# A change to a kernel

A Trainium2 kernel in raw Bass. Each change is traced through the code before it is run; then its result is given, and at the end why.

## The inputs

From the reference program:

~~~python
kernel_name = 'mk_sandwich_d1_jaxref_r8_2447eb'
_drawn_inputs = setup_inputs
def setup_inputs(seed: int=0):
    np.random.seed(seed)
    _w = jnp.asarray
    def _L0_attn_setup():
        import jax, jax.numpy as jnp
        import numpy as np
        EMBED_DIM = 256
        N_HEADS = 16
        HEAD_DIM = EMBED_DIM // N_HEADS
        B, T = (2, 256)
        def rope(x, pos):
            half = HEAD_DIM // 2
            freqs = 10000.0 ** (-jnp.arange(half, dtype=jnp.float32) / half)
            theta = pos[:, None].astype(jnp.float32) * freqs[None, :]
            sin = jnp.sin(theta)[None, None, :, :]
            cos = jnp.cos(theta)[None, None, :, :]
            x1 = x[..., 0::2]
            x2 = x[..., 1::2]
            return jnp.concatenate([x1 * cos - x2 * sin, x1 * sin + x2 * cos], axis=-1)
        key = jax.random.key(seed)
        k1, k2, k3, k4, k5 = jax.random.split(key, 5)
        bound_qkv = 1.0 / np.sqrt(EMBED_DIM)
        return {'x': jax.random.normal(k1, (B, T, EMBED_DIM), dtype=jnp.float32), 'w_qkv': jax.random.uniform(k2, (3 * EMBED_DIM, EMBED_DIM), minval=-bound_qkv, maxval=bound_qkv), 'b_qkv': jax.random.uniform(k3, (3 * EMBED_DIM,), minval=-bound_qkv, maxval=bound_qkv), 'w_out': jax.random.uniform(k4, (EMBED_DIM, EMBED_DIM), minval=-bound_qkv, maxval=bound_qkv), 'b_out': jax.random.uniform(k5, (EMBED_DIM,), minval=-bound_qkv, maxval=bound_qkv)}
    _L0_attn_in = _L0_attn_setup()
    def _L0_ffn_setup():
        import jax, jax.numpy as jnp
        import numpy as np
        B, S, D, H = (4, 256, 256, 1024)
        def fwht(x):
            orig_shape = x.shape
            n = orig_shape[-1]
            x = x.reshape(-1, n)
            h = 1
            while h < n:
                xb = x.reshape(-1, n // (2 * h), 2, h)
                a = xb[:, :, 0, :]
                b = xb[:, :, 1, :]
                x = jnp.stack([a + b, a - b], axis=2).reshape(-1, n)
                h *= 2
            scale = jnp.asarray(1.0 / np.sqrt(n), dtype=x.dtype)
            return (x * scale).reshape(orig_shape)
        key = jax.random.key(seed)
        kx, k1, k2, k3 = jax.random.split(key, 4)
        x = jax.random.normal(kx, (B, S, D), dtype=jnp.float32)
        W1 = jax.random.normal(k1, (H, D), dtype=jnp.float32) * (1.0 / np.sqrt(D))
        W2 = jax.random.normal(k2, (D, H), dtype=jnp.float32) * (1.0 / np.sqrt(H))
        W3 = jax.random.normal(k3, (H, D), dtype=jnp.float32) * (1.0 / np.sqrt(D))
        return {'x': x, 'W1': W1, 'W2': W2, 'W3': W3}
    _L0_ffn_in = _L0_ffn_setup()
    _d = {'L0_attn_x': _L0_attn_in['x'], 'L0_attn_w_qkv': _L0_attn_in['w_qkv'], 'L0_attn_b_qkv': _L0_attn_in['b_qkv'], 'L0_attn_w_out': _L0_attn_in['w_out'], 'L0_attn_b_out': _L0_attn_in['b_out'], 'L0_ffn_W1': _L0_ffn_in['W1'], 'L0_ffn_W2': _L0_ffn_in['W2'], 'L0_ffn_W3': _L0_ffn_in['W3']}
    _x0 = _d['L0_attn_x']
    _d['L0_attn_x'] = jax.random.normal(jax.random.fold_in(jax.random.key(seed), 1), (4, 512, 256), dtype=_x0.dtype)
    del _x0
    return _d
def setup_inputs(seed=0):
    import zlib
    import numpy as np
    out = dict(_drawn_inputs(seed))
    spreads = {}
    factors = {}
    for name, (base, spread) in spreads.items():
        noise = np.random.default_rng([zlib.crc32(name.encode()), seed]).standard_normal(out[name].shape)
        drawn = base * np.exp(spread * noise) if base else spread * noise
        out[name] = jnp.asarray(drawn.astype(out[name].dtype))
    for name, factor in factors.items():
        out[name] = (out[name] * factor).astype(out[name].dtype)
    return out
~~~

## The kernel

This version passes the check below. Parts that the changes do not touch are left out, as marked.

~~~python
from contextlib import ExitStack
import concourse.bass as bass
from concourse import mybir
F32 = mybir.dt.float32
F32R = mybir.dt.float32r
BF16 = mybir.dt.bfloat16
ALU = mybir.AluOpType
ACT = mybir.ActivationFunctionType
AX = mybir.AxisListType
BATCHES, TOKENS, DIM, HIDDEN, HEADS = 4, 512, 256, 1024, 16
HEAD = DIM // HEADS
P = 128
TILES = TOKENS // P
CH = DIM // P
HCH = HIDDEN // P
PAIRS = HEADS // 2
# ... lines 17 to 19 left out
X_BANK = [0, 1, 2, 5]
H_BANK = [6, 5, 4, 5]
N_BANK = [5, 7, 5, 7]
# ... lines 23 to 26 left out
HEAD_ROWS = 3 * HEAD
QK_ROWS = 2 * HEAD_ROWS
MAX_ROWS = 2 * HEADS
KEY_COL = [0, 512, 1024, 896]
P_COLS = 1280
# ... lines 32 to 45 left out
SCORE_NO = [sum(u[0] == "scores" for u in UNITS[:n]) for n in range(len(UNITS))]
# ... lines 47 to 56 left out
MIX = {
    "PE": """q0 o0 o1 n0 o2 o3 n1 y0 b0 n2 y1 n3 y2 q1 b1 r0 q2 y3 b2 r1 q3 r2 i0 i0 i0 b3 i0 i0 i0 H0
        r3 H1 i0 i0 i0 u0 H2 u1 i0 i0 i0 H3 u4 u5 u2 u3""".split(),
    "ACT": """S n0 n1 q0 n2 n3 b0 q1 r0 b1 q2 b2 r1 q3 r2 b3 N0 N1 H0 N2 r3 H1 H2 N3 H3 u3""".split(),
    "DVE": """o0 d0 o1 d1 l0 o2 o3 d2 d3 s0 l1 l2 c0 s1 v0 l3 s2 r0 R0 c1 R1 t0 r1 w0 s3 v1 c2 t1 R2 r2
        t2 R3 w1 c3 r3 L0 L1 t3 L2 L3""".split(),
# ... lines 63 to 71 stand in the diff
    "PE": """o0 o1 n0 n1 o2 y0 n2 o3 y1 n3 y2 i0 y3 H0 H1 i0 u0 H2 u1 u4 H3 u2 u3 u5""".split(),
    "ACT": """S n0 n1 n2 n3 N0 N1 H0 N2 H1 N3 H2 H3 u3""".split(),
    "DVE": """o0 o1 d0 d1 l0 o2 l1 d2 s0 o3 d3 l2 s1 v0 l3 s2 R0 R1 s3 v1 w0 R2 R3 w1 L0 L1 L2 L3""".split(),
    "POOL": """v0 v1 w0 w1""".split(),
# ... lines 76 to 111 left out
        for half in (0, 2):
# ... lines 113 to 125 left out
        at = out.index(("gate", a, 0))
# ... lines 127 to 133 left out
            at += 1 if later > 0 else -1
        out.insert(at, ("gate", a, 0))
    return out
PROBS = 10
# ... lines 138 to 145 stand in the diff
EARLY_SEND = (False, False)
NORMS = {"x": range(4), "y0": range(2), "y1": range(2, 4), "h0": range(2), "h1": range(2, 4),
         "z0": range(2), "z1": range(2, 4)}
VARIANCE_STEPS = {n: 2 * len(r) + 1 for n, r in NORMS.items()}
LN_STEPS = {n: steps + (n[0] == "h") for n, steps in VARIANCE_STEPS.items()}
def layer_kernel(nc, x, w_qkv, b_qkv, w_out, b_out, w1, w3, w2, rope, hadamard, eye, mask, selector, out):
    ctx = ExitStack()
    with ctx:
# ... lines 154 to 158 left out
        wo_s = sb("wo_s", [P, 2, CH, DIM], F32R)
        w1_s = sb("w1_s", [P, 2, CH, HIDDEN], F32R)
        w3_s = sb("w3_s", [P, 2, CH, HIDDEN], F32R)
        w2_s = sb("w2_s", [P, 2, HCH, DIM], F32R)
        bias_s = sb("bias_s", [P, 4 * DIM], F32R)
# ... lines 164 to 168 left out
        q_t = sb("q_t", [P, PAIRS, TOKENS], F32R)
        k_t = sb("k_t", [P, HEADS, TOKENS], F32R)
        xt = q_t[:, 0:4, :].rearrange("p (s c) t -> p s c t", s=2)
        v_t = sb("v_t", [P, TILES, HEADS, 2 * HEAD])
        def arena(name, words):
            start = nc.sbuf_base
            sb(name, [P, words])
            def place(tensor, shape, dt=F32, word=0):
                words_used = 1
                for n in shape[1:]:
                    words_used *= n
                assert word + words_used // (2 if dt == BF16 else 1) <= words
                return nc.alloc_sbuf_tensor_at(tensor, shape, dt, offset=start + 4 * word)
            return place
        place = arena("attend_arena", PROBS * P_COLS)
        probs = place("probs", [P, PROBS, P_COLS])
        qk_s = place("qk_s", [P, 2, 4, TOKENS], F32R)
# ... lines 186 to 190 left out
        raw_bias = place("raw_bias", [P, 4 * DIM], word=9216)[:, :]
        bias_h = place("bias_h", [P, 4 * DIM], F32R, word=10240)[:, :]
        raw_wqkv = place("raw_wqkv", [P, CH * 3 * DIM], word=6656)[:, :]
        raw_wo = place("raw_wo", [P, CH * DIM], word=8192)[:, :]
        had = place("had", [P, P], word=11264)[:, :]
        had_s = place("had_s", [P, P], F32R, word=11264 + P)
# ... lines 197 to 201 left out
        place = arena("turned_arena", 2 * CH * TOKENS)
        xt2 = place("xt2", [P, 2, CH, TOKENS], F32R)
        raw_w1 = place("raw_w1", [P, CH * HIDDEN])[:, :]
# ... lines 205 to 209 left out
        raw_w3 = xy[:, :, :, :].rearrange("p a b c -> p (a b c)")
# ... lines 211 to 224 left out
        ps = ctx.enter_context(nc.psum_tensor("ps", [P, 8, 512], F32))
# ... lines 226 to 236 left out
        S = {n: sem("s_" + n) for n in names}
# ... lines 238 to 240 left out
        def triple(eng, o, lhs, rhs, first, last, skip=False):
            for n, (i, j) in enumerate(((0, 0), (0, 1), (1, 0))):
                ins = eng.matmul(o, lhs(i), rhs(j), start=first and n == 0, stop=last and n == 2,
# ... lines 244 to 246 left out
        def _(sp):
            def load_x(b):
                xv = x[bass.ds(b * TOKENS, TOKENS), :].rearrange("(t p) d -> p t d", p=P)
                sp.dma_start(xa[:, :, :], xv).then_inc(S["x_in"], 16)
            def load_xr(b):
                xv = x[bass.ds(b * TOKENS, TOKENS), :].rearrange("(t p) d -> p t d", p=P)
                sp.dma_start(xr, xv).then_inc(S["xr_in"], 16)
            def pack_qk(b, early_send):
                def halves(half):
                    return slice(half * TOKENS // 2, (half + 1) * TOKENS // 2)
                def send(half):
                    done = S["scratch_in" if half == 0 else "scratch_in_late"]
                    c = halves(half)
                    rows = scratch.rearrange("s (c a) e p j t -> (a e p) (s c) j t", c=CH)
                    def store_rows(part, blocks, term):
                        sp.dma_start(rows[:, blocks, term, c], qk_s[:, part, blocks, c].bitcast(F32)).then_inc(done, 16)
                    sp.wait_ge(S["qk_h"], b * TILES + (half + 1) * TILES // 2)
                    store_rows(0, slice(0, 2 * CH), 0)
                    store_rows(0, slice(CH, 2 * CH), 2)
                    store_rows(0, slice(0, CH), 1)
                    sp.wait_ge(S["qk_l"], b * TILES + (half + 1) * TILES // 2)
                    store_rows(1, slice(CH, 2 * CH), 1)
# ... lines 269 to 275 stand in the diff
                                     scratch[1, :, e, :, :, c].rearrange("a p j t -> (p j) a t"))\
                          .then_inc(S["qk_in" if half == 0 else "qk_in_late"], 16)
                def fetch_q(half):
                    c = halves(half)
                    sp.dma_start(q_words[0:QK_ROWS, :, c], scratch[0, :, :, :, :, c].rearrange("a e p j t -> (e p j) a t"))\
                      .then_inc(S["qk_in" if half == 0 else "qk_in_late"], 16)
# ... lines 282 to 290 stand in the diff
                else:
                    fetch_q(0)
                    send(1)
                fetch_k(1)
                fetch_q(1)
            def store(b):
                for half in range(2):
                    tiles = slice(2 * half, 2 * half + 2)
                    sp.wait_ge(S["final"], b * TILES + 2 * half + 2)
                    ov = out[bass.ds(b * TOKENS + half * (TOKENS // 2), TOKENS // 2), :].rearrange("(t p) d -> p t d", p=P)
                    sp.dma_start(ov, y[:, tiles, :]).then_inc(S["out_sent"], 16)
            load_x(0)
            sp.dma_start(sel[QK_ROWS:P, :], selector).then_inc(S["selector_in"], 16)
            sp.dma_start(raw_wqkv.rearrange("p (c n) -> p c n", c=CH),
                         w_qkv.rearrange("(c p) n -> p c n", p=P)).then_inc(S["w_qkv_in"], 16)
            sp.dma_start(ident[:, :], eye).then_inc(S["eye_in"], 16)
            sp.dma_start(raw_bias[:, 0:3 * DIM], b_qkv.partition_broadcast(P)).then_inc(S["bias_in"], 16)
            sp.dma_start(raw_bias[:, 3 * DIM:], b_out.partition_broadcast(P)).then_inc(S["bias_in"], 16)
            sp.dma_start(had, hadamard).then_inc(S["const_in"], 16)
            sp.dma_start(raw_w2.rearrange("p (c n) -> p c n", c=HCH),
                         w2.rearrange("(c p) n -> p c n", p=P)).then_inc(S["w2_in"], 16)
            sp.dma_start(rope_t[:, :, :, :].rearrange("p t a b -> p t (a b)"),
                         rope.rearrange("(t p) a -> p t a", p=P)).then_inc(S["const_in"], 16)
            sp.dma_start(mask_f, mask).then_inc(S["const_in"], 16)
            for w, raw in ((w_out, raw_wo), (w1, raw_w1), (w3, raw_w3)):
# ... lines 316 to 322 stand in the diff
            pack_qk(1, EARLY_SEND[1])
            for b in range(1, BATCHES - 1):
                load_x(b + 1)
                store(b - 1)
                sp.wait_ge(S["out_sent"], b * 32)
                load_xr(b)
                pack_qk(b + 1, EARLY_SEND[1])
            store(BATCHES - 2)
            sp.wait_ge(S["out_sent"], (BATCHES - 1) * 32)
            load_xr(BATCHES - 1)
            store(BATCHES - 1)
            sp.wait_ge(S["out_sent"], 32 * BATCHES)
        @block.tensor
        def _(pe):
            def turn_x(b, t):
                pe.wait_ge(S["norm_x"], b * TILES + t + 1)
                for c in range(CH):
                    ins = pe.transpose(ps[:, X_BANK[t], c * P:c * P + P], xa[:, t, c * P:c * P + P], ident[:, :])
                ins.then_inc(S["turned_x"], 1)
            def qkv(b, t):
                pe.wait_ge(S["xt_l"], b * TILES + t + 1)
                if t >= 2:
                    pe.wait_ge(S["qk_copied"], b * TILES + t - 1)
# ... lines 346 to 348 left out
                if b == 0 and t == 0:
                    pe.wait_ge(S["sixty_made"], 1)
                    pe.wait_ge(S["bias_s"], 1)
# ... lines 352 to 354 left out
            def values_product(b, t):
# ... lines 356 to 362 left out
                pe.matmul(ps[:, 2, 0:DIM], sixty_fourth[:, :], bias_s[:, 2 * DIM:3 * DIM], start=False, stop=True)\
                  .then_inc(S["v_done"], 1)
            def turn_qk(b, t):
                pe.wait_ge(S["rotated"], b * TILES + t + 1)
                if t >= 1:
                    pe.wait_ge(S["qk_l"], b * TILES + t)
                for c in range(4):
                    ins = pe.transpose(ps[:, 7, c * P:c * P + P], rot[:, t % 2, c * P:c * P + P], ident[:, :])
                ins.then_inc(S["turned_qk"], 1)
# ... lines 372 to 379 stand in the diff
                        pe.wait_ge(S["placed_act"], PICKS // 2)
                        pe.wait_ge(S["placed_dve"], PICKS // 2)
                    else:
                        pe.wait_ge(S["qk_in_late"], b * 48)
                if before:
                    if UNITS[before[-1]][0] == "turn":
                        pe.wait_ge(S["rows_in"], 2 * (b * N_TURNS + UNITS[before[-1]][1] + 1))
                    else:
                        pe.wait_ge(S["maxed"], b * N_SCORES + SCORE_NO[before[-1]] + 1)
# ... lines 389 to 401 left out
                for i, h in enumerate(heads):
                    ins = pe.matmul(o[:, i * keys:(i + 1) * keys], q_t[0:QK_ROWS, h // 2, qt * P:qt * P + P],
                                    k_t[0:QK_ROWS, h, 0:keys], start=(i == 0), stop=(i == len(heads) - 1),
                                    skip_group_check=True)
                ins.then_inc(S["scored"], 1)
            def score_t(b, h):
                if h >= 2:
                    pe.wait_ge(S["exp_done"], b * HEADS + h - 1)
                for kt in range(TILES):
                    col = 3 * (h % 2) * 512 + KEY_COL[kt]
                    n = TOKENS - kt * P
                    ins = pe.matmul(ps[:, col // 512, col % 512:col % 512 + n], k_t[:, h, kt * P:kt * P + P],
                                    q_t[:, h // 2, kt * P:TOKENS], start=(kt != 3), stop=(kt != 1), skip_group_check=True)
                ins.then_inc(S["st_done"], 1)
            def values(b, g, kt):
# ... lines 417 to 424 left out
                for j in range(4):
                    h = 4 * g + j
                    ins = pe.matmul(ps[32 * j:32 * j + 32, 6 + g % 2, kt * P:TOKENS], v_t[:, kt, h, :],
                                    probs[:, h % PROBS, KEY_COL[kt]:KEY_COL[kt] + TOKENS - kt * P],
                                    start=(kt == 0), stop=(kt == TILES - 1), skip_group_check=True)
                if kt == TILES - 1:
                    ins.then_inc(S["pv_done"], 1)
# ... lines 432 to 451 left out
            def turn_o(b, t):
# ... lines 453 to 456 left out
                for g in range(GROUPS):
                    ins = pe.transpose(ps[:, 3 + t % 2, g * P:g * P + P], o_t[:, g, t * P:t * P + P], ident[:, :])
                ins.then_inc(S["turned_o"], 1)
            def turn_n(b, t):
# ... lines 461 to 463 left out
                for c in range(CH):
                    ins = pe.transpose(ps[:, N_BANK[t], c * P:c * P + P], y[:, t, c * P:c * P + P], ident[:, :])
                ins.then_inc(S["turned_n"], 1)
            def out_product(b, t):
# ... lines 468 to 473 left out
                for c in range(CH):
                    triple(pe, o, lambda s: xt2[:, s, c, t * P:t * P + P],
                           lambda s: wo_s[:, s, c, :], c == 0 and t % 2 == 0, False, skip=True)
                pe.matmul(o, sixty_fourth[:, :], bias_s[:, 3 * DIM:4 * DIM], start=False, stop=t % 2 == 1,
                          skip_group_check=True).then_inc(S["y_done"], 1)
            def turn_h(b, t):
# ... lines 480 to 484 left out
                for c in range(CH):
                    ins = pe.transpose(ps[:, H_BANK[t], c * P:c * P + P], y[:, t, c * P:c * P + P], ident[:, :])
                ins.then_inc(S["turned_h"], 1)
            def idle_products(count):
                for _ in range(count):
                    pe.matmul(ps[:, 3, :], wqkv_s[:, 0, 0, 0:P], wqkv_s[:, 0, 1, 0:512], start=True, stop=True)
            def ahead_of(order, m, kind):
                return [int(n[1]) for n in order[:order.index(m)] if n[0] == kind]
# ... lines 493 to 498 stand in the diff
                        pe.wait_ge(S["qk_l"], (b + 1) * TILES + len(ahead_of(order, m, "r")))
                    if m[0] == "i":
                        pe.wait_ge(S["normed"], b * TILES + TILES)
                        idle_products(2)
                    elif m[0] == "q":
                        qkv(b + 1, t)
                    elif m[0] == "b":
                        values_product(b + 1, t)
                    elif m[0] == "r":
                        turn_qk(b + 1, t)
                    elif m[0] == "o":
                        turn_o(b, t)
                    elif m[0] == "n":
                        turn_n(b, t)
                    elif m[0] == "y":
                        out_product(b, t)
                    elif m[0] == "H":
                        turn_h(b, t)
                    elif m[0] == "u":
                        up(b, t // 4, t % 4)
            def up(b, a, i):
                half, n = i // 2, i % 2
                if a == 0 and n == 0:
                    pe.wait_ge(S["xt2_l"], b * TILES + 2 * half + 2)
                if a == 1 and i == 0:
                    pe.wait_ge(S["normed"], b * TILES + TILES)
                if i < 2 and a < 2 and b < BATCHES - 1:
                    pe.wait_ge(S["qk_copied" if a == 0 else "v_copied"], (b + 2) * TILES)
# ... lines 527 to 530 left out
                for k in range(CH):
                    ins = triple(pe, ps[:, up_bank(b, a) + n, c], lambda s: w[:, s, k, a * P:a * P + P],
                                 lambda s: xt2[:, s, k, c], k == 0 and half == 0, k == CH - 1 and half == 1, skip=True)
                if i == 3:
                    ins.then_inc(S["up_done"], 1)
            def down(b, a, t):
                if b == BATCHES - 1 and a == HCH - 1:
                    pe.wait_ge(S["low_piece"], t // 2 + 1)
                elif t == 0:
                    pe.wait_ge(S["hid_l"], b * HCH + a + 1)
                if a == 0 and t == 2 and b < BATCHES - 1:
                    pe.wait_ge(S["qk_l"], (b + 2) * TILES)
                ins = triple(pe, ps[:, 6 + t // 2, (t % 2) * DIM:(t % 2) * DIM + DIM],
                             lambda s: hid_s[:, a % 2, s, t * P:t * P + P], lambda s: w2_s[:, s, a, :],
                             a == 0 and t % 2 == 0, a == HCH - 1 and t % 2 == 1, skip=True)
                if a == HCH - 1 and t == TILES // 2 - 1:
                    ins.then_inc(S["down_half"], 1)
                if t == TILES - 1:
                    ins.then_inc(S["down_done"], 1)
            def feed_forward(b, steps):
                for kind, n, i in steps:
                    if kind == "up" and (n, i) not in AHEAD:
                        up(b, n, i)
                    elif kind == "down":
# ... lines 555 to 567 stand in the diff
                        columns = [t[:, pair % 4, :] for t in choose_q]
                    else:
                        head = 2 * (n - PAIRS // 2) + i
# ... lines 571 to 578 stand in the diff
                pe.wait_ge(S["had_made"], 1)
                pe.wait_ge(S["w2_l"], 2)
                for c in (2 * piece, 2 * piece + 1):
                    for part in range(2):
                        ins = pe.matmul(ps[:, c // 2, (c % 2) * DIM:(c % 2) * DIM + DIM], had_s[:, :],
                                        w2_s[:, part, c, :], start=(c % 2 == 0 and part == 0),
                                        stop=(c % 2 == 1 and part == 1), skip_group_check=True)
                ins.then_inc(S["transformed"], 1)
            pe.wait_ge(S["zeroed"], 2)
            for n in range(14):
                pe.matmul(bank(7), k_t[0:QK_ROWS, 0, 0:P], k_t[0:QK_ROWS, 1, :], start=True, stop=True, skip_group_check=True)
            pe.wait_ge(S["eye_in"], 16)
            for t in range(TILES):
                turn_x(0, t)
            pe.wait_ge(S["wqkv_l"], 2)
            mix(-1, FIRST_MIX["PE"])
# ... lines 595 to 601 stand in the diff
                for piece in range(4):
                    if n == FIRST_W2_PARTS["transform"][piece]:
                        pe.wait_ge(S["v_copied"], TILES)
                        transform(piece)
# ... lines 606 to 608 left out
            for b in range(BATCHES - 1):
                attend(b, True)
                if b == 0:
                    pe.wait_ge(S["wo_l"], 1)
                    pe.wait_ge(S["out_bias"], 2)
# ... lines 614 to 616 left out
                mix(b, MIX["PE"])
# ... lines 618 to 622 left out
        def _(act):
            def high(b, t, turned, src, dst, done):
                act.wait_ge(S[turned], b * TILES + t + 1)
                act.activation(dst, src, ACT.Copy).then_inc(S[done], 1)
# ... lines 627 to 632 left out
            def copy_qk(b, t):
# ... lines 634 to 637 left out
                act.activation(qk_b[:, t % 2, :], bank(t % 2), ACT.Copy).then_inc(S["qk_copied"], 1)
            def copy_v(b, t):
                act.wait_ge(S["v_done"], b * TILES + t + 1)
# ... lines 641 to 658 left out
            def hid_high(b, a):
                if b == BATCHES - 1 and a == HCH - 1:
                    act.wait_ge(S["down_done"], b * HCH + a - 1)
                    for half in range(2):
                        c = slice(half * TOKENS // 2, (half + 1) * TOKENS // 2)
                        act.wait_ge(S["gate_piece"], half + 1)
                        act.activation(hid_s[:, a % 2, 0, c], gate[:, a % 2, c], ACT.Copy).then_inc(S["high_piece"], 1)
# ... lines 666 to 669 left out
                act.activation(hid_s[:, a % 2, 0, :], gate[:, a % 2, :], ACT.Copy).then_inc(S["hid_h"], 1)
            def score_unit(b, n, banks):
                kind, turn, heads = UNITS[n]
                if kind == "turn":
                    qt, first, stop = TURNS[turn]
                    act.wait_ge(S["max_turned"], b * N_TURNS + turn + 1)
                    for pairs in (slice(first // 2, first // 2 + 1), slice(first // 2 + 1, stop // 2)):
                        act.activation(q_t[QK_ROWS:P, pairs, qt * P:qt * P + P],
                                       ps[0:MAX_ROWS, banks[n], 0:P].unsqueeze(1)
                                       .broadcast_to([MAX_ROWS, pairs.stop - pairs.start, P]),
                                       ACT.Copy).then_inc(S["rows_in"], 1)
                    return
                turn = turn_of(UNITS[n])
                if turn is not None:
                    qt, first, stop = TURNS[turn]
                    act.wait_ge(S["maxed"], b * N_SCORES + SCORE_NO[n] + 1)
                    if qt >= 2:
                        act.wait_ge(S["max_turned"], b * N_TURNS + (qt - 1 if first == 0 else turn))
                    act.activation(max_s[:, qt % 2, 0, first:stop], maxima[:, qt % 2, first:stop], ACT.Copy)\
                       .then_inc(S["max_h"], 1)
# ... lines 690 to 696 stand in the diff
                    elif m[0] == "r":
                        qk_high(b + 1, t)
                    elif m[0] == "n":
                        high(b, t, "turned_n", two(ps[:, N_BANK[t], 0:DIM]), xt2[:, 0, :, t * P:t * P + P], "on_h")
                    elif m[0] == "N":
                        act.wait_ge(S["ln_h%d" % (t // 2)], b + 1)
                        act.activation(y[:, t, :], xr[:, t, :], ACT.Identity, scale=rstd["h"][:, t:t + 1],
                                       bias=shift["h"][:, t:t + 1]).then_inc(S["norm_h"], 1)
                    elif m == "S":
                        act.activation(spare[:, :], minus_half[:, 0:1], ACT.Silu)
                    elif m[0] == "H":
                        high(b, t, "turned_h", two(ps[:, H_BANK[t], 0:DIM]), xt2[:, 0, :, t * P:t * P + P], "xt2_h")
                    elif m == "u3":
                        silu(b, 0)
            def feed_forward(b, steps):
                for kind, n, i in steps:
                    if kind == "up" and i == 3:
                        silu(b, n)
                    elif kind == "gate":
                        hid_high(b, n)
                        if n == HCH - 1 and b < BATCHES - 1:
                            act.activation(spare[:, :], minus_half[:, 0:1], ACT.Exp)
                    elif kind == "unit":
# ... lines 720 to 730 stand in the diff
                act.activation(k_t[QK_ROWS:P, h, :], sel[QK_ROWS:P, h].unsqueeze(2).broadcast_to([MAX_ROWS, 4, TOKENS]),
                               ACT.Copy).then_inc(S["made_sel"], 1)
            act.wait_ge(S["selector_in"], 16)
# ... lines 734 to 736 left out
            split(wqkv_s, raw_wqkv)
            for t in range(TILES):
                xt_high(0, t)
            act.wait_ge(S["bias_in"], 32)
            act.activation(bias_h[:, 0:3 * DIM], raw_bias[:, 0:3 * DIM], ACT.Copy).then_inc(S["bias_h"], 1)
            act.activation(bias_s[0:P // 2, 0:3 * DIM], raw_bias[0:P // 2, 0:3 * DIM], ACT.Copy).then_inc(S["bias_s"], 1)
# ... lines 743 to 756 stand in the diff
                        select(part)
                if n == FIRST_W2_PARTS["split"]:
                    act.wait_ge(S["w2_turned"], 3)
                    act.activation(w2_s[:, 0, :, :].rearrange("p c n -> p (c n)"), mixed_w2, ACT.Copy).then_inc(S["w2_h"], 1)
                for piece in range(4):
                    if n == FIRST_W2_PARTS["words"][piece]:
                        act.wait_ge(S["transformed"], piece + 1)
                        act.activation(raw_w2[:, piece * 512:piece * 512 + 512], bank(piece), ACT.Copy, scale=W2_SCALE)\
                           .then_inc(S["transformed_words"], 1)
                if n == FIRST_W2_PARTS["high"]:
                    act.wait_ge(S["transformed_words"], 4)
                    act.activation(w2_s[:, 0, :, :].rearrange("p c n -> p (c n)"), raw_w2, ACT.Copy)\
# ... lines 769 to 784 left out
        def _(pool):
# ... lines 786 to 801 left out
            def rope_products(b, t):
                pool.wait_ge(S["qk_copied"], b * TILES + t + 1)
# ... lines 804 to 808 left out
                for e in range(2):
                    ins = pool.tensor_tensor(o[:, :, e, :], src[:, :, 1 - e, :],
                                             tab[:, 1, e, :].unsqueeze(1).broadcast_to([P, 2 * HEADS, HALF]), ALU.mult)
                ins.then_inc(S["roped_s"], 1)
            def hid_low(b, a):
                pool.wait_ge(S["hid_h"], b * HCH + a + 1)
                pool.tensor_tensor(hid_s[:, a % 2, 1, :], gate[:, a % 2, :], hid_s[:, a % 2, 0, :].bitcast(F32),
                                   ALU.subtract).then_inc(S["hid_l"], 1)
            def max_low(b, n):
                turn = turn_of(UNITS[n])
                if turn is not None:
                    qt, first, stop = TURNS[turn]
                    pool.wait_ge(S["max_h"], b * N_TURNS + turn + 1)
                    pool.tensor_tensor(max_s[:, qt % 2, 1, first:stop], maxima[:, qt % 2, first:stop],
                                       max_s[:, qt % 2, 0, first:stop].bitcast(F32), ALU.subtract).then_inc(S["max_l"], 1)
# ... lines 824 to 833 left out
            def iteration(b, order, steps):
# ... lines 835 to 841 left out
                for m in order["POOL"]:
                    if m[0] == "e":
                        rope_products(b + 1, int(m[1]))
                    elif m[0] in "vw":
                        root(b, {"v": "y", "w": "h"}[m[0]] + m[1])
                        shift_of(b, {"v": "y", "w": "h"}[m[0]] + m[1])
                for kind, n, i in steps:
                    if kind == "gate" and b < BATCHES - 1:
                        hid_low(b, n)
                    elif kind == "unit":
                        max_low(b + 1, n)
                    elif kind == "ln_z":
# ... lines 854 to 856 left out
                        elif i == 1:
                            shift_of(b, "z0")
                            shift_of(b, "z1")
            def butterflies(n):
                src, dst = (raw_w2, mixed_w2) if n % 2 == 0 else (mixed_w2, raw_w2)
# ... lines 862 to 867 stand in the diff
                a, o = (w.rearrange("p (u e n) -> p u e n", e=2, n=DIM << n) for w in (src, dst))
                pool.tensor_tensor(o[:, :, 0, :], a[:, :, 0, :], a[:, :, 1, :], ALU.add)
                pool.tensor_tensor(o[:, :, 1, :], a[:, :, 0, :], a[:, :, 1, :], ALU.subtract).then_inc(S["w2_turned"], 1)
            def w2_low(half):
                rows = slice(half * HCH // 2, (half + 1) * HCH // 2)
                words = slice(half * HCH * DIM // 2, (half + 1) * HCH * DIM // 2)
                pool.wait_ge(S["w2_h"], 1)
                pool.tensor_tensor(w2_s[:, 1, rows, :].rearrange("p c n -> p (c n)"), mixed_w2[:, words],
                                   w2_s[:, 0, rows, :].rearrange("p c n -> p (c n)").bitcast(F32), ALU.subtract)\
# ... lines 877 to 880 left out
            pool.memset(k_t[0:QK_ROWS, 0:HEADS // 2, :].bitcast(F32), 0.0).then_inc(S["zeroed"], 1)
# ... lines 882 to 887 left out
            for part, terms_q, terms_k in ((0, (0, 1), (0, 2)), (1, (2,), (1,))):
                for j in terms_q:
                    to = choose_q[part].rearrange("p a (e w j) -> p a e w j", e=2, j=3)[:, :, :, :, j]
                    for e in range(2):
                        pool.tensor_copy(to[:, :, e, :], rows[:, :, e, :])
                for j in terms_k:
                    to = choose_k[part].rearrange("p a (u w j) -> p a u w j", u=3, j=3)[:, :, :, :, j]
                    for e in range(2):
                        ins = pool.tensor_copy(to[:, :, 2 * e, :], rows[:, :, e, :])
            ins.then_inc(S["picks_made"], 1)
            pool.wait_ge(S["split_h"], 1)
            pool.tensor_tensor(wqkv_s[:, 1, 1, :], raw_wqkv[:, 3 * DIM:6 * DIM], wqkv_s[:, 0, 1, :].bitcast(F32), ALU.subtract)\
                .then_inc(S["wqkv_l"], 1)
            pool.wait_ge(S["const_in"], 48)
# ... lines 902 to 914 left out
        def _(dve):
# ... lines 916 to 926 left out
            def low(b, t, ready, src, h, dst, done):
                dve.wait_ge(S[ready], b * TILES + t + 1)
                dve.tensor_tensor(dst, src, h.bitcast(F32), ALU.subtract).then_inc(S[done], 1)
# ... lines 930 to 937 left out
            def rope_cos(b, t):
                dve.wait_ge(S["qk_copied"], b * TILES + t + 1)
# ... lines 940 to 949 left out
            def score_unit(b, n, banks):
# ... lines 951 to 959 left out
                for i, h in enumerate(heads):
                    ins = dve.tensor_tensor_reduce(masked_scores[:, SCORE_NO[n] % 2, i * keys:(i + 1) * keys], ps[:, banks[n], i * keys:(i + 1) * keys],
                                                   mask_row[:, TOKENS - keys:], 1.0, -3e38, ALU.add, ALU.max,
                                                   maxima[:, qt % 2, h:h + 1])
                ins.then_inc(S["maxed"], 1)
# ... lines 965 to 967 left out
            def norm_x(b):
                dve.wait_ge(S["ln_x"], b + 1)
                for t in range(TILES):
                    dve.tensor_scalar(xa[:, t, :], xa[:, t, :], rstd["x"][:, t:t + 1], shift["x"][:, t:t + 1],
                                      ALU.mult, ALU.subtract).then_inc(S["norm_x"], 1)
# ... lines 973 to 984 left out
            def projected(t):
                return ps[:, Y_BANK[t // 2], (t % 2) * DIM:(t % 2) * DIM + DIM]
            def mix(b, order):
# ... lines 988 to 994 stand in the diff
                    elif m[0] == "t":
                        qk_low(b + 1, t)
                    elif m[0] == "o":
                        sums(b, t)
                    elif m[0] == "d":
                        quotient(b, t)
                    elif m[0] == "v":
                        variance(b, "y" + m[1])
                    elif m[0] == "w":
                        dve.wait_ge(S["resid"], b * TILES + 2 * t + 2)
                        tile_stats("h" + m[1], 2 * t + 1, xr[:, 2 * t + 1, :])
                        variance(b, "h" + m[1])
                    elif m[0] == "l":
                        low(b, t, "on_h", two(ps[:, N_BANK[t], 0:DIM]), xt2[:, 0, :, c], xt2[:, 1, :, c], "on_l")
                    elif m[0] == "s":
                        dve.wait_ge(S["y_done"], b * TILES + t + 1)
                        tile_stats("y%d" % (t // 2), t, projected(t))
                    elif m[0] == "R":
                        dve.wait_ge(S["root_y%d" % (t // 2)], b + 1)
                        dve.scalar_tensor_tensor(out=xr[:, t, :], in0=projected(t), scalar=rstd["y"][:, t:t + 1],
                                                 in1=xr[:, t, :], op0=ALU.mult, op1=ALU.add).then_inc(S["resid"], 1)
                        if t % 2:
                            dve.wait_ge(S["resid"], b * TILES + t)
                            tile_stats("h%d" % (t // 2), t - 1, xr[:, t - 1, :])
                    elif m[0] == "L":
                        low(b, t, "xt2_h", two(ps[:, H_BANK[t], 0:DIM]), xt2[:, 0, :, c], xt2[:, 1, :, c], "xt2_l")
            def hid_low(b, a):
                dve.wait_ge(S["hid_h"], b * HCH + a + 1)
                dve.tensor_tensor(hid_s[:, a % 2, 1, :], gate[:, a % 2, :], hid_s[:, a % 2, 0, :].bitcast(F32),
                                  ALU.subtract).then_inc(S["hid_l"], 1)
            def last_gate(b, a):
                halves = [slice(half * TOKENS // 2, (half + 1) * TOKENS // 2) for half in range(2)]
                for half, c in enumerate(halves):
                    dve.wait_ge(S["silu_piece"], half + 1)
                    dve.tensor_tensor(gate[:, a % 2, c], gate[:, a % 2, c], ps[:, up_bank(b, a) + 1, c], ALU.mult)\
                       .then_inc(S["gate_piece"], 1)
                for half, c in enumerate(halves):
                    dve.wait_ge(S["high_piece"], half + 1)
                    dve.tensor_tensor(hid_s[:, a % 2, 1, c], gate[:, a % 2, c], hid_s[:, a % 2, 0, c].bitcast(F32),
                                      ALU.subtract).then_inc(S["low_piece"], 1)
# ... lines 1035 to 1069 left out
            def bias_low(words, n, done):
                dve.wait_ge(S["bias_h"], n)
                dve.tensor_tensor(bias_s[P // 2:P, words], raw_bias[P // 2:P, words], bias_h[P // 2:P, words].bitcast(F32),
                                  ALU.subtract).then_inc(S[done], 1)
            def split(w, raw, ready, n, done):
                dve.wait_ge(S[ready], n)
                dve.tensor_tensor(w[:, 1, :, :].rearrange("p c n -> p (c n)"), raw,
                                  w[:, 0, :, :].rearrange("p c n -> p (c n)").bitcast(F32), ALU.subtract)\
                   .then_inc(S[done], 1)
            def iteration(b, order, steps):
                if order is MIX:
                    layer_x(b + 1)
                if b == 0:
                    split(w2_s, raw_w2, "transformed_h", 1, "transformed_l")
                    for n in TAIL_UNITS:
                        score_unit(b, n, FIRST_UNIT_BANKS)
                    dve.wait_ge(S["picked"], PICKS)
                    split(w3_s, raw_w3, "split_h", 4, "w3_l")
# ... lines 1088 to 1091 left out
                if b == 0:
                    split(w1_s, raw_w1, "split_h", 3, "w1_l")
                copy_o(b, 1)
                copy_o(b, 2)
                if order is MIX:
                    for t in range(TILES):
                        xt_low(b + 1, t)
# ... lines 1099 to 1109 stand in the diff
            norm_x(0)
            dve.wait_ge(S["split_h"], 1)
            dve.tensor_tensor(wqkv_s[:, 1, 0, :], raw_wqkv[:, 0:3 * DIM], wqkv_s[:, 0, 0, :].bitcast(F32), ALU.subtract)\
               .then_inc(S["wqkv_l"], 1)
# ... lines 1114 to 1130 stand in the diff
            for b in range(BATCHES - 1):
                iteration(b, MIX, STEPS)
            iteration(BATCHES - 1, MIX_LAST, STEPS_LAST)
def kernel(**inputs):
# ... lines 1135 to 1138 left out
    g = {k.split("L0_")[1]: np.asarray(v) for k, v in inputs.items()}
    order = np.arange(3 * DIM).reshape(3, HEADS, HALF, 2)
    order = np.concatenate([order[:2].transpose(0, 1, 3, 2).reshape(-1), order[2].reshape(-1)])
    theta = np.arange(TOKENS, dtype=np.float32)[:, None] * (
        np.float32(10000.0) ** (-np.arange(HALF, dtype=np.float32) / np.float32(HALF)))[None, :]
    cos, sin = np.cos(theta), np.sin(theta)
    had = np.array([[1.0]], np.float32)
    while had.shape[0] < P:
        had = np.block([[had, had], [had, -had]]).astype(np.float32)
# ... lines 1148 to 1170 left out
~~~

## The check

Each version is built for the chip and then run in the instruction-level simulator with its race detector on. The run must end, and the outputs must be finite and agree with the reference within bounds. A version can fail by a data race, a semaphore race, a deadlock, NaN or inf, wrong values, a read of memory that it has not written, or a refusal by the build. The simulator fills memory that was never written with NaN and refuses most reads of bytes that still belong to an earlier tile.

## Change 1, to the kernel above

~~~diff
--- before.py
+++ after.py
@@ -63,9 +63,9 @@
     "POOL": """e0 v0 e1 e2 v1 w0 e3 w1""".split(),
 }
 FIRST_MIX = {
-    "PE": """q0 q1 q2 r0 r1 b0 q3 b1 r2 b2 b3 r3""".split(),
-    "ACT": """q0 q1 q2 r0 r1 q3 b0 b1 b2 r2 b3 r3""".split(),
-    "DVE": """c0 r0 c1 c2 t0 r1 t1 r2 c3 r3 t2 t3""".split(),
+    "PE": """q0 q1 q2 r0 r1 p0 b0 q3 p1 b1 p2 r2 b2 p3 b3 r3 p4 p5""".split(),
+    "ACT": """q0 q1 q2 r0 r1 q3 b0 p0 b1 b2 r2 p2 b3 r3 p4""".split(),
+    "DVE": """c0 r0 c1 c2 t0 r1 t1 r2 p1 c3 r3 t2 p3 t3 p5""".split(),
     "POOL": """e0 e1 e2 e3""".split(),
 }
 MIX_LAST = {
@@ -138,8 +138,12 @@
 def up_bank(b, a):
     return 2 * (a % (3 if b == BATCHES - 1 else 2))
 FIRST_SELECTOR = {2: 27, 3: 38}
-PICKS = 12
-PICKS_BEFORE = [0, 0, 0, 7, 8, 9, 10, 11, 11, 11, 11, 11]
+PICK_ORDER = [(0, n) for n in (4, 5, 6, 7, 0, 1, 8, 9, 2, 10, 11, 3)] + [(1, n) for n in range(12)]
+PICKS = len(PICK_ORDER)
+PICK_BANK = [3, 4, 5, 6, 3, 4, 0, 1, 2, 0, 1, 2] + [n % 4 for n in range(12)]
+PICKS_BEFORE = [0, 0, 0, 0, 0, 0, 2, 2, 2, 3, 3, 3, 4, 4, 5, 7, 8, 9, 10, 11, 11, 11, 11, 11]
+EARLY_PICKS = sum(m[0] == 'p' for m in FIRST_MIX['PE'])
+FIRST_WEIGHTS = {'wo': 2, 'w1': 5, 'w3': 8}
 BUTTERFLIES_BEFORE = [0, 3, 4]
 FIRST_W2_PARTS = {'split': 10, 'transform': [22, 25, 26, 29], 'words': [23, 31, 31, 32], 'high': 34}
 ROOT_AFTER = 9
@@ -269,7 +273,7 @@
                     store_rows(1, slice(0, CH), 2)
                 def fetch_k(half):
                     c = halves(half)
-                    sp.wait_ge(S["scratch_in" if half == 0 else "scratch_in_late"], (b + 1 - half) * 80)
+                    sp.wait_ge(S["scratch_in" if half == 0 else "scratch_in_late"], b * 80)
                     for e in range(2):
                         dst = k_words[HEAD_ROWS * e:HEAD_ROWS * e + HEAD_ROWS, :, c]
                         sp.dma_start(dst.rearrange("p (a e) t -> p e a t", e=2)[:, e, :, :],
@@ -282,9 +286,6 @@
                 send(0)
                 fetch_k(0)
                 sp.wait_ge(S["v_done"], b * TILES + TILES)
-                if b == 0:
-                    fetch_q(0)
-                    return
                 if early_send:
                     send(1)
                     fetch_q(0)
@@ -316,7 +317,7 @@
                 sp.dma_start(raw.rearrange("p (c n) -> p c n", c=CH), w.rearrange("(c p) n -> p c n", p=P))\
                   .then_inc(S["w_in"], 16)
             sp.wait_ge(S["zeroed"], 2)
-            pack_qk(0, EARLY_SEND[0])
+            sp.wait_ge(S["v_done"], TILES)
             load_x(1)
             sp.wait_ge(S["w3_l"], 1)
             load_xr(0)
@@ -372,8 +373,13 @@
             def score_unit(b, n, banks):
                 kind, qt, heads = UNITS[n]
                 before = [i for i in range(n) if banks[i] == banks[n]]
+                if n == 0 and b:
+                    pe.wait_ge(S["qk_in"], b * 48)
+                if b == 0 and n < 4:
+                    placed = [PICK_ORDER[p][0] == 0 and PICKS_BEFORE[p] <= n for p in range(PICKS)]
+                    pe.wait_ge(S["placed_act"], sum(placed[0::2]))
+                    pe.wait_ge(S["placed_dve"], sum(placed[1::2]))
                 if n == 0:
-                    pe.wait_ge(S["qk_in"], (b + 1) * 48)
                     pe.wait_ge(S["qk_l"], b * TILES + TILES)
                 if kind == "scores" and qt == TILES // 2 and heads[0] == 0:
                     if b == 0:
@@ -493,6 +499,8 @@
             def mix(b, order):
                 for m in order:
                     t = int(m[1]) if m[1:].isdigit() else 0
+                    if m[0] == "p":
+                        pick(t)
                     if m[0] == "r" and [n for n in ahead_of(order, m, "n") if N_BANK[n] == 7]:
                         pe.wait_ge(S["on_l"], b * TILES + max(n for n in ahead_of(order, m, "n") if N_BANK[n] == 7) + 1)
                     if m[0] == "n" and N_BANK[t] == 7 and ahead_of(order, m, "r"):
@@ -555,13 +563,18 @@
                         down(b, n, i)
                     elif kind == "unit":
                         score_unit(b + 1, n, UNIT_BANKS)
-            def pick(n):
-                if n == 0:
+            def pick(p):
+                half, n = PICK_ORDER[p]
+                tokens = slice(half * TOKENS // 2, (half + 1) * TOKENS // 2)
+                if p == 0:
                     pe.wait_ge(S["picks_made"], 1)
-                    pe.wait_ge(S["qk_l"], TILES)
+                pe.wait_ge(S["qk_l"], (half + 1) * TILES // 2)
+                if PICK_BANK[p] < 3:
+                    pe.wait_ge(S["qk_copied"], TILES)
                     pe.wait_ge(S["v_copied"], TILES)
-                if n >= 4:
-                    pe.wait_ge(S["placed_act" if n % 2 == 0 else "placed_dve"], (n - 4) // 2 + 1)
+                before = [i for i in range(p) if PICK_BANK[i] == PICK_BANK[p]]
+                if before:
+                    pe.wait_ge(S["placed_act" if before[-1] % 2 == 0 else "placed_dve"], before[-1] // 2 + 1)
                 for i in range(2):
                     if n < PAIRS // 2:
                         pair, chunk = 2 * n + i, (2 * n + i) // 4
@@ -571,8 +584,8 @@
                         chunk = CH + head // 8
                         columns = [t[:, head // 2 % 4, HEAD_ROWS * i:HEAD_ROWS * i + QK_ROWS] for t in choose_k]
                     for part in range(2):
-                        ins = pe.matmul(ps[0:QK_ROWS, n % 4, i * DIM:i * DIM + DIM], columns[part],
-                                        qk_s[:, part, chunk, TOKENS // 2:TOKENS], start=(i == 0 and part == 0),
+                        ins = pe.matmul(ps[0:QK_ROWS, PICK_BANK[p], i * DIM:i * DIM + DIM], columns[part],
+                                        qk_s[:, part, chunk, tokens], start=(i == 0 and part == 0),
                                         stop=(i == 1 and part == 1), skip_group_check=True)
                 ins.then_inc(S["picked"], 1)
             def transform(piece):
@@ -595,7 +608,7 @@
             pe.wait_ge(S["eyes_made"], 1)
             idle_products(IDLE_FIRST)
             for n in range(N_UNITS):
-                for p in range(PICKS):
+                for p in range(EARLY_PICKS, PICKS):
                     if PICKS_BEFORE[p] == n:
                         pick(p)
                 score_unit(0, n, FIRST_UNIT_BANKS)
@@ -690,7 +703,9 @@
             def mix(b, order):
                 for m in order:
                     t = int(m[1]) if m[1:].isdigit() else 0
-                    if m[0] == "q":
+                    if m[0] == "p":
+                        place(t)
+                    elif m[0] == "q":
                         copy_qk(b + 1, t)
                     elif m[0] == "b":
                         copy_v(b + 1, t)
@@ -720,11 +735,15 @@
                         score_unit(b + 1, n, UNIT_BANKS)
             def split(w, raw):
                 act.activation(w[:, 0, :, :].rearrange("p c n -> p (c n)"), raw, ACT.Copy).then_inc(S["split_h"], 1)
-            def place(n):
-                act.wait_ge(S["picked"], n + 1)
-                to = (q_t[0:QK_ROWS, 2 * n:2 * n + 2, TOKENS // 2:TOKENS] if n < PAIRS // 2 else
-                      k_t[0:QK_ROWS, 2 * n - PAIRS:2 * n - PAIRS + 2, TOKENS // 2:TOKENS])
-                act.activation(to, ps[0:QK_ROWS, n % 4, :].rearrange("p (a t) -> p a t", a=2), ACT.Copy)\
+            def place(p):
+                half, n = PICK_ORDER[p]
+                tokens = slice(half * TOKENS // 2, (half + 1) * TOKENS // 2)
+                act.wait_ge(S["picked"], p + 1)
+                if n < PAIRS // 2:
+                    act.wait_ge(S["v_done"], TILES)
+                to = (q_t[0:QK_ROWS, 2 * n:2 * n + 2, tokens] if n < PAIRS // 2 else
+                      k_t[0:QK_ROWS, 2 * n - PAIRS:2 * n - PAIRS + 2, tokens])
+                act.activation(to, ps[0:QK_ROWS, PICK_BANK[p], :].rearrange("p (a t) -> p a t", a=2), ACT.Copy)\
                    .then_inc(S["placed_act"], 1)
             def select(n):
                 h = slice(4 * n, 4 * n + 4)
@@ -743,14 +762,18 @@
             mix(-1, FIRST_MIX["ACT"])
             act.activation(bias_h[:, 3 * DIM:], raw_bias[:, 3 * DIM:], ACT.Copy).then_inc(S["bias_h"], 1)
             act.activation(bias_s[0:P // 2, 3 * DIM:], raw_bias[0:P // 2, 3 * DIM:], ACT.Copy).then_inc(S["out_bias"], 1)
+            act.activation(had_s[:, :], had, ACT.Copy).then_inc(S["had_made"], 1)
             act.wait_ge(S["w_in"], 48)
-            split(wo_s, raw_wo)
-            split(w1_s, raw_w1)
-            split(w3_s, raw_w3)
             for n in range(N_UNITS):
-                for p in range(0, PICKS, 2):
+                for p in range(EARLY_PICKS + EARLY_PICKS % 2, PICKS, 2):
                     if PICKS_BEFORE[p] == n:
                         place(p)
+                if n == FIRST_WEIGHTS["wo"]:
+                    split(wo_s, raw_wo)
+                if n == FIRST_WEIGHTS["w1"]:
+                    split(w1_s, raw_w1)
+                if n == FIRST_WEIGHTS["w3"]:
+                    split(w3_s, raw_w3)
                 score_unit(0, n, FIRST_UNIT_BANKS)
                 for part, unit in FIRST_SELECTOR.items():
                     if unit == n:
@@ -862,6 +885,14 @@
                 if n == 0:
                     pool.wait_ge(S["w2_in"], 16)
                     pool.wait_ge(S["wqkv_l"], 2)
+                    pool.wait_ge(S["bias_h"], 2)
+                    pool.tensor_tensor(bias_s[P // 2:P, 3 * DIM:], raw_bias[P // 2:P, 3 * DIM:],
+                                       bias_h[P // 2:P, 3 * DIM:].bitcast(F32), ALU.subtract).then_inc(S["out_bias"], 1)
+                    pool.wait_ge(S["out_bias"], 2)
+                    pool.wait_ge(S["split_h"], 2)
+                    pool.tensor_tensor(wo_s[:, 1, :, :].rearrange("p c n -> p (c n)"), raw_wo,
+                                       wo_s[:, 0, :, :].rearrange("p c n -> p (c n)").bitcast(F32), ALU.subtract)\
+                        .then_inc(S["wo_l"], 1)
                     pool.wait_ge(S["wo_l"], 1)
                 else:
                     pool.wait_ge(S["w2_turned"], n)
@@ -988,7 +1019,9 @@
                 for m in order:
                     t = int(m[1]) if m[1:].isdigit() else 0
                     c = slice(t * P, t * P + P)
-                    if m[0] == "c":
+                    if m[0] == "p":
+                        place(t)
+                    elif m[0] == "c":
                         rope_cos(b + 1, t)
                     elif m[0] == "r":
                         rotate(b + 1, t)
@@ -1099,11 +1132,15 @@
                 copy_o(b, 3)
                 mix(b, order["DVE"])
                 feed_forward(b, vector_steps(steps))
-            def place(n):
-                dve.wait_ge(S["picked"], n + 1)
-                to = (q_t[0:QK_ROWS, 2 * n:2 * n + 2, TOKENS // 2:TOKENS] if n < PAIRS // 2 else
-                      k_t[0:QK_ROWS, 2 * n - PAIRS:2 * n - PAIRS + 2, TOKENS // 2:TOKENS])
-                dve.tensor_copy(to, ps[0:QK_ROWS, n % 4, :].rearrange("p (a t) -> p a t", a=2)).then_inc(S["placed_dve"], 1)
+            def place(p):
+                half, n = PICK_ORDER[p]
+                tokens = slice(half * TOKENS // 2, (half + 1) * TOKENS // 2)
+                dve.wait_ge(S["picked"], p + 1)
+                if n < PAIRS // 2:
+                    dve.wait_ge(S["v_done"], TILES)
+                to = (q_t[0:QK_ROWS, 2 * n:2 * n + 2, tokens] if n < PAIRS // 2 else
+                      k_t[0:QK_ROWS, 2 * n - PAIRS:2 * n - PAIRS + 2, tokens])
+                dve.tensor_copy(to, ps[0:QK_ROWS, PICK_BANK[p], :].rearrange("p (a t) -> p a t", a=2)).then_inc(S["placed_dve"], 1)
             dve.memset(k_t[0:QK_ROWS, HEADS // 2:HEADS, :].bitcast(F32), 0.0).then_inc(S["zeroed"], 1)
             dve.memset(v_t[:, :, :, HEAD:2 * HEAD], 1.0).then_inc(S["ones_made"], 1)
             layer_x(0)
@@ -1114,17 +1151,14 @@
             for t in range(TILES):
                 xt_low(0, t)
             bias_low(slice(0, 3 * DIM), 1, "bias_l")
-            dve.wait_ge(S["const_in"], 48)
-            mix(-1, FIRST_MIX["DVE"])
-            split(wo_s, raw_wo, "split_h", 2, "wo_l")
             dve.tensor_copy(ident_r[:, :], ident[:, :]).then_inc(S["eyes_made"], 1)
             dve.memset(mask_row[:, 0:TOKENS - P], 0.0).then_inc(S["mask_made"], 1)
+            dve.wait_ge(S["const_in"], 48)
             dve.tensor_copy(mask_row[:, TOKENS - P:], mask_f).then_inc(S["mask_made"], 1)
-            bias_low(slice(3 * DIM, 4 * DIM), 2, "out_bias")
-            dve.tensor_copy(had_s[:, :], had).then_inc(S["had_made"], 1)
+            mix(-1, FIRST_MIX["DVE"])
             dve.wait_ge(S["mask_made"], 2)
             for n in range(N_UNITS):
-                for p in range(1, PICKS, 2):
+                for p in range(EARLY_PICKS + 1 - EARLY_PICKS % 2, PICKS, 2):
                     if PICKS_BEFORE[p] == n:
                         place(p)
                 score_unit(0, n, FIRST_UNIT_BANKS)
~~~

### Trace

1. The diff, in order.
   - FIRST_MIX gains picks p0 to p5.
   - PICK_ORDER has 24 entries (half, n). PICK_BANK, EARLY_PICKS (6) and FIRST_WEIGHTS are new, and PICKS_BEFORE now has 24 entries.
   - fetch_k waits for `b * 80`. The b == 0 branch and `pack_qk(0, ...)` go, and SP waits `v_done` instead.
   - PE score_unit waits `qk_in` only for b > 0, and `placed_*` for b == 0.
   - PE mix dispatches picks. pick takes half, bank and waits from tables. The unit loop starts at p = 6.
   - ACT and DVE place follow the same tables. ACT makes had_s and spreads the weight splits over units 2, 5 and 8.
   - Pool butterflies(0) makes the output-bias low half and `wo_s` low.
   - The DVE preamble moves ident_r and mask_row ahead of mix, and drops the wo split, the out_bias low half and had_s.

2. DMA counts. Batch 0 no longer stores. Each later batch adds five stores of 16, so `scratch_in` reaches 80 at b=1 and 240 at b=3, equal to `b * 80`; the late semaphore behaves the same. fetch_k(0) adds 32 and fetch_q(0) adds 16, so `qk_in >= b * 48` reads 48, 96, 144. The totals match at first, middle and last trips.

3. Does a pick cover each operand of units 0 to 3? PICK_ORDER 4, 5, 6, 7, 0, 1 gives k heads 0 to 7 and q pairs 0 to 3. Picks 6 to 8 (8, 9, 2) give heads 8 to 11; picks 9 to 11 give 12 to 15. The PE's sums are 3/3 at n=0 and n=1, 5/4 at n=2 and 6/6 at n=3. These agree with place parity: ACT takes even p, DVE odd p. The half-1 picks give 12 increments per engine, and PICKS // 2 is 12.

4. `xt` aliases `q_t[:, 0:4, :]`, read by qkv and values_product. Can p4 overwrite it too soon? place has `if n < PAIRS // 2: act.wait_ge(S["v_done"], TILES)`, and DVE has the same. PE q3 precedes b3 in its stream, so v_done = 4 also covers qkv. Places into k_t follow `picked`, and the PE waited `zeroed` 2 long before.

5. p0 needs qk_l 2, supplied by DVE t1, behind c2, which needs qk_copied 3 from ACT q2, behind PE q2, which comes before p0. DVE p1 needs picked 2; PE p1 follows only q3 and b0. PE r3 needs rotated 4 and qk_l 3, both of which DVE reaches before p3. ACT p2 needs picked 3, issued before PE r2. PE p4 needs placed_act 1 and p5 needs placed_dve 1, from ACT p0 and DVE p1. No printed cycle.

6. Pool butterflies(0) waits `split_h` 2, and ACT gives it at unit 2. ACT must first pass units 0 and 1, then p6 and p8. A turn unit at index 0 or 1 would need Pool, but the coverage in step 3 treats units 0 to 3 as the first score units. UNITS itself is left out, and no cycle can be shown.

7. Reads of arena data by Pool. `raw_wo` starts at word 8192 and raw_bias at 9216, inside later probs slots. ACT waits `w2_turned` 3 at n == 10, after butterflies(0), before any attend exponential. Pool's `out_bias` 2 fence and `split_h` 2 order its own inputs, so those reads are covered.

8. had_s on ACT has no printed `const_in` wait nearby. ACT r0 waits for turned_qk, which follows DVE rotate, and DVE waits `const_in` 48 before its mix. The wait reaches ACT through that chain. ident_r on DVE follows xt_low, which follows a PE transpose issued after `eye_in`; this closes as well.

9. PSUM banks of the early picks: 3, 4, 5, 6, 3, 4. Bank 5 held turn_x tile 3; p2 follows q3, whose `xt_l` 4 wait covers both readers. Reuse by p4 waits placed_act 1. Banks 0 to 2 for p6 onward wait qk_copied and v_copied at TILES. Bank 3 is next used by a pick at p15 before unit 7, which waits placed_act 3.

10. Who else writes bank 3? idle_products does:
   `pe.matmul(ps[:, 3, :], wqkv_s[:, 0, 0, 0:P], ..., start=True, stop=True)`.
   After `mix(-1, FIRST_MIX["PE"])`, the PE runs `pe.wait_ge(S["eyes_made"], 1)` and then `idle_products(IDLE_FIRST)`. The last mix items are p4 and p5, and p4 has just put q pairs 0 and 1 into bank 3. Its only reader is ACT place(4), which waits picked 5 and reads `ps[0:QK_ROWS, 3, :]`.

11. Is that read ordered before the idle matmul? The PE's waits after p4 are:
   - p5: qk_l 2, and placed_dve 1 from p1;
   - eyes_made 1, which DVE now raises before its mix.
   None comes from ACT place(4), whose increment is the third of placed_act. That value is first awaited in `score_unit(0, 0, ...)`, after the idle matmuls. In the old code no pick result was live at this point, since the first pick was inside the unit loop.

12. The consequence: the PE overwrites bank 3 while ACT may be reading it, or before it reads. The Trainium skill's PSUM page says a TensorE write and a ScalarE read on one bank and quadrant at once is a collision that the chip does not arbitrate. The simulator's detector needs only the missing order. q heads 0 to 3 would also be damaged.

13. The value of IDLE_FIRST is in a left-out line. At zero the call issues nothing and the fault vanishes. The diff leaves it unchanged, and the old code had a DMA round trip to fill at this place, which favours a positive count.

14. Weighing. The DMA counts, pick coverage, xt alias, weight splits and mix order all close. The one access that nothing printed orders is the idle product's write to bank 3 against ACT's read of p4. It comes before the first score unit, so the forecast is a data race there, limited only by the unseen count.

Verdict before the run: it fails with a data race (chance of passing: 44 in 100).

### Result

The version passed the check.

## Why change 1 passed

A near version failed with a data race:

~~~text
RaceCondition: Serialization hazard (Pool instruction with Q7 core 0 reading SBUF partitions 64-79 then Pool instruction with Q7 core 4 reading SBUF partitions 64-79): the earlier instruction is Pool instruction #33 and engine Pool is only synchronized with Pool instructions through #32 when the current instruction issues; two Q7 cores both reading, or both writing, the same 16 SBUF partitions at the same time can corrupt data and hang the Pool engine (seen on trn2 hardware). Make the Pool engine wait for the earlier instruction's completion before it issues the current one.
Earlier instruction:
[cut]
~~~

From that version to this one:

~~~diff
--- before.py
+++ after.py
@@ -889,4 +889,5 @@
                     pool.tensor_tensor(bias_s[P // 2:P, 3 * DIM:], raw_bias[P // 2:P, 3 * DIM:],
                                        bias_h[P // 2:P, 3 * DIM:].bitcast(F32), ALU.subtract).then_inc(S["out_bias"], 1)
+                    pool.wait_ge(S["out_bias"], 2)
                     pool.wait_ge(S["split_h"], 2)
                     pool.tensor_tensor(wo_s[:, 1, :, :].rearrange("p c n -> p (c n)"), raw_wo,
~~~

Pool now computes two low halves back to back in `butterflies(0)`. The first reads `raw_bias[P // 2:P, 3 * DIM:]` and `bias_h[P // 2:P, 3 * DIM:]`, which start at partition 64, so Q7 core 0 reads partitions 64-79. The second reads `raw_wo` and `wo_s` over all 128 partitions, so core 4 reads 64-79.

The near version lacks only `pool.wait_ge(S["out_bias"], 2)` between them. Its message names that pattern: core 0 on 64-79, then core 4 on 64-79, with Pool synchronized only through #32. Instruction #33 is likely the bias subtraction, since the operands are cut.

The line closes it because `out_bias` gets one increment from ACT's `bias_s` copy and one from Pool's own subtraction. Value 2 therefore includes Pool's completion. The remaining wait, `split_h` 2, comes from ACT and says nothing about it. After the second subtraction, `pool.wait_ge(S["wo_l"], 1)` likewise makes Pool wait for its own increment.

The rule about two cores is stated in the message. The Trainium skill's GPSIMD page adds that consecutive Pool instructions are no barrier between cores.

In the kernel before the change, both subtractions ran on DVE (`bias_low` and `split`), so this Pool pair did not exist. The simulator pass leaves the chip open; this version's chip run is not run.

The trace in hindsight. Steps 12 to 14 went wrong. Steps 10 and 11 read the bank and the waits correctly, but step 12 took it as given that `idle_products(IDLE_FIRST)` writes bank 3 before ACT's `place(4)` is done, and step 14 built the forecast on that. Step 13 granted that a zero count issues nothing, then took a positive count from a guess about purpose. The printed lines show no order between the two accesses, but they also show no such write being issued. That the count is zero is likely from the pass, not proved, so the result names no second fault.

Step 7 met the deciding line and misread it. It said the `out_bias` fence orders Pool's inputs. The first subtraction's inputs are covered by `bias_h` 2, and the second's include no bias buffer. The only use of `out_bias` 2 for the next instruction is Pool against Pool. Comparing the partition starts, `P // 2:P` against all rows, would have shown it before the run. No step compared how the cores of the two neighbours map to partitions. Step 3 also miscounts in its last sentence: the half-1 picks give 6 increments per engine, which bring the total with half 0 to 12.

To carry over. When work moves to Pool, compare the start partitions of consecutive Pool instructions.
